# Cross-attention, selective-scan mixer and quantised feed-forward layer over four batches

A Trainium2 kernel in raw Bass, and a series of changes to it. Each change is traced through the code, then its result is given.

Each trip of the B = 4 loop runs 16 attention heads of eight steps, while the jobs and bank uses in JOBS and BANKS slot the mixer, the feed-forward part and the next batch's projections into those steps. The sync engine loads each head's split keys and queries into a ring of four slots in kp and qp, counted on s_slot; pass1 makes the scores whose row maxima DVE takes, and pass2 makes the scores that ACT exponentiates. All other matmuls but those that write ps_o share one PSUM bank, ps_x, whose fills are counted on s_xfull and whose reads are counted on s_xfree. For each of 16 states ACT writes dA, Pool writes dBu from a B row in bc, DVE scans, and Pool (DVE under AFTER) applies the C row, ordered by s_dA, s_dBu, s_scan, s_hc and s_y. The last batch's mixer and feed-forward work runs after the loop under AFTER.

## The inputs

The reference program's inputs, by name, type and shape:

~~~text
x: float32 [4, 256, 256]
ctx_512: float32 [4, 4096, 128]
L0_xattn_Wq: float32 [256, 256]
L0_xattn_Wkv: float32 [512, 128]
L0_xattn_Wo: float32 [256, 256]
L0_attn_in_proj_w: float32 [1024, 256]
L0_attn_conv_w: float32 [512, 1, 4]
L0_attn_conv_b: float32 [512]
L0_attn_x_proj_w: float32 [48, 512]
L0_attn_dt_proj_w: float32 [512, 16]
L0_attn_dt_proj_b: float32 [512]
L0_attn_A_log: float32 [512, 16]
L0_attn_D: float32 [512]
L0_attn_out_proj_w: float32 [256, 512]
L0_ffn_w_gate: float32 [1024, 256]
L0_ffn_w_up: float32 [1024, 256]
L0_ffn_w_down: float32 [256, 1024]
~~~

## The kernel

This version passes the check below. Parts that the changes do not touch are left out, as marked.

~~~python
from contextlib import ExitStack
import concourse.bass as bass
from concourse import mybir
F32 = mybir.dt.float32
BF16 = mybir.dt.bfloat16
ALU = mybir.AluOpType
ACT = mybir.ActivationFunctionType
AX_X = mybir.AxisListType.X
P = 128
B = 4
NQ = 256
NK = 4096
D = 256
DL = 128
NH = 16
DH = D // NH
QT = NQ // P
DT = D // P
KT = NK // P
NC = NK // 512
HG = P // DH
HT = NH // HG
STEPS = KT // 4
UNITS = QT * NC
LEAD = 6
PARTS_K = (0, 0, 0, 1, 1, 2)
PARTS_Q = (0, 1, 2, 0, 1, 0)
SROWS = len(PARTS_K) * DH
MROWS = SROWS + 2
VW = DH + 1
RING = 4
EPS = 1e-5
SPACING = 3.3
E = 2 * D
ET = E // P
NS = 16
NX = 3 * NS
FI = 1024
FT = FI // P
ROUND = 1.5 * 2.0 ** 23
NLN = 3
VSTEPS = 140
NWEIGHTS = 11
LOADS = 2 * len(PARTS_K) * 16
def _timetable():
    banks, jobs = {}, {}
    def bank(h, s, *use):
        banks.setdefault((h, s), []).append(use)
    def job(h, s, *what):
        jobs.setdefault((h, s), []).append(what)
# ... lines 51 to 58 left out
    job(0, 7, "norm_ln", "mix")
    job(1, 0, "norm_rows", "mix")
    bank(1, 1, "xnT", "mix")
    for i, at in enumerate([(1, 3), (1, 7), (2, 1), (2, 3)]):
        bank(*at, "in", i)
    at = iter([(1, 5), (2, 0), (1, 6), (2, 1), (2, 2), (2, 3), (2, 5), (2, 6)])
    for tap in range(4):
        for half in range(2):
            job(*next(at), "tap", tap, half)
    job(3, 1, "silu")
    bank(3, 3, "xproj")
    bank(3, 7, "dt", 0)
    bank(4, 1, "dt", 1)
    job(4, 2, "softplus_nabs")
    job(4, 3, "softplus_exp")
    job(4, 4, "softplus_u")
    job(4, 5, "softplus_ln")
    job(4, 6, "softplus_sum")
    job(5, 1, "start_y")
    for n in range(NS):
        T = 41 + int(SPACING * n)
        job(T // 8, T % 8, "decay", n, 0)
        job((T + 1) // 8, (T + 1) % 8, "decay", n, 1)
        job((T + 1) // 8, (T + 1) % 8, "state", n, 0)
        job((T + 2) // 8, (T + 2) % 8, "state", n, 1)
    job(9, 6, "norm_stats", "att")
    job(9, 7, "norm_ln", "att")
    job(10, 1, "norm_rows", "att")
    bank(10, 3, "xnT", "att")
    bank(11, 3, "q", 0)
    bank(11, 7, "q", 1)
    job(12, 7, "q_parts", 0)
    job(13, 0, "q_parts", 1)
    job(12, 1, "gate_y")
    bank(12, 3, "mixout", 0)
    bank(12, 7, "mixout", 1)
    job(13, 0, "norm_stats", "ffn")
    job(13, 1, "norm_ln", "ffn")
    job(13, 2, "norm_rows", "ffn")
    job(13, 3, "x_scale")
    job(13, 3, "quantise_x", 0)
    job(13, 4, "quantise_x", 1)
    bank(13, 5, "xqT")
    for t, at in enumerate((((13, 7), (14, 1), (14, 1), (14, 3), (14, 3), (14, 5), (14, 5), (14, 6), (14, 7), (15, 1), (15, 3)),
                            ((14, 3), (14, 7), (14, 7), (15, 1), (15, 1), (15, 2), (15, 3), (15, 4), (15, 5), (15, 6), (15, 7)))):
        bank(*at[0], "gate", t, 0)
        bank(*at[1], "up", t, 0)
        bank(*at[2], "gate", t, 1)
        bank(*at[3], "up", t, 1)
        job(*at[4], "h_max", t, 0)
        job(*at[5], "h_max", t, 1)
        job(*at[6], "h_scale", t)
        job(*at[7], "quantise_h", t, 0)
        job(*at[8], "quantise_h", t, 1)
# ... lines 113 to 117 left out
BANKS, JOBS = _timetable()
MIXER = ("in", "xproj", "dt", "mixout", "xqT", "gate", "up", "hT", "down")
MIXER_JOBS = ("take_residual", "tap", "silu", "softplus_nabs", "softplus_exp", "softplus_u", "softplus_ln",
              "softplus_sum", "start_y", "decay", "state", "gate_y", "x_scale", "quantise_x", "h_max",
              "h_scale", "quantise_h")
SETUP, AFTER = "setup", "after"
def beside(h, s):
    return BANKS.get((h, s), []) + JOBS.get((h, s), [])
def _order(table, keep=lambda what: True):
    return [what for h in range(NH) for s in range(STEPS) for what in table.get((h, s), ()) if keep(what)]
K_FIRST = [(0, c) for c in range(NC)] + [(1, c) for c in range(3)]
def k_unit(h):
    return (1, h + 3, 0) if h < 5 else (0, h - 5, 1) if h < 13 else (1, h - 13, 1)
def v_unit(h):
    return (1, h, 0) if h < NC else (0, h - NC, 1)
USES_FIRST = [("sums",), ("xnT", "att"), ("q", 0), ("q", 1)]
# ... lines 134 to 136 left out
USES = _order(BANKS)
USES_LAST = [("proj", 0, 0), ("proj", 0, 1), ("xnT", "mix")] + _order(BANKS, lambda u: u[0] in MIXER)
LAST = [("proj", 0, 0), ("proj", 0, 1)]
# ... lines 140 to 142 left out
NF, NU = len(USES_FIRST), len(USES)
IN_FIRST = {u: i + 1 for i, u in enumerate(USES_FIRST)}
IN_ROUND = {u: i + 1 for i, u in enumerate(USES)}
IN_LAST = {u: i + 1 for i, u in enumerate(USES_LAST)}
def is_(b, part):
    return isinstance(b, str) and b == part
def nth_use(b, use):
    if isinstance(b, str):
        return IN_FIRST[use] if b == SETUP else NF + B * NU + IN_LAST[use]
    return b * NU + (NF + IN_ROUND[use])
def nth(b, per, n, first=0):
    if isinstance(b, str):
        return n if b == SETUP else B * per + first + n
    return b * per + (first + n)
def build(nc, x, ctxT, wqT, wkT, wvT, woR, winT, conv_w, conv_b, xprojT, dtwT, dtb, A_log, Dw, woutT,
          wgT, wuT, wdT, ident, out):
    es = ExitStack()
    with es:
        def sb(name, shape, dt=F32):
            return es.enter_context(nc.sbuf_tensor(name, shape, dt))
        def sem(name):
            return es.enter_context(nc.semaphore(name))
        def flat(t):
            return t[:, :, :].rearrange("p a b -> p (a b)")
# ... lines 167 to 247 left out
        ps_s = es.enter_context(nc.psum_tensor("ps_s", [P, 2, 2, 512], F32))
        ps_m = es.enter_context(nc.psum_tensor("ps_m", [P, 2, 512], F32))
        ps_o = es.enter_context(nc.psum_tensor("ps_o", [P, 512], F32))
        ps_x = es.enter_context(nc.psum_tensor("ps_x", [P, 512], F32))
        px_b = ps_x[:, :].bitcast(BF16)
        bcd = nc.dram_tensor("bc_scratch", [2 * NS, NQ], F32, kind="Internal").ap()
# ... lines 254 to 304 left out
        s_out = sem("result_stored")
        s_gap = sem("between_waits")
        def fill_wait(eng, b, use):
            eng.wait_ge(s_xfree, nth_use(b, use) - 1)
        def full_wait(eng, b, use):
            eng.wait_ge(s_xfull, nth_use(b, use))
        def free_wait(eng, b, use):
            eng.wait_ge(s_xfree, nth_use(b, use))
        def slot_loads(b, h):
            return nth(b, NH // RING * LOADS, (h // RING + 1) * LOADS)
        block = es.enter_context(nc.Block())
        @block.sync
        def _(sp):
            def load_head(h, which=range(len(PARTS_K))):
                slot, t, r = h % RING, (h % NH) // HG, (h % HG) * DH
                for i in which:
                    rows = slice(i * DH, (i + 1) * DH)
                    sp.dma_start(kp[rows, slot, :], kpart[r:r + DH, PARTS_K[i], t, :]).then_inc(s_slot[slot], 16)
                    sp.dma_start(qp[rows, slot, :], qpart[r:r + DH, PARTS_Q[i], t, :]).then_inc(s_slot[slot], 16)
            def load_ctx(batch, kind, c):
                src = ctxT[0:1] if isinstance(batch, int) else ctxT[bass.ds(batch, 1)]
                sp.dma_start(ctx_c[:, "KV".index(kind), :],
                             src[:, :, c * 512:(c + 1) * 512].rearrange("a p n -> (a p) n")).then_inc(s_ctx[kind], 16)
            def load_wo(h):
                sp.dma_start(wo_s[:, (h + 1) % 2, :], woR[h % NH]).then_inc(s_wo[(h + 1) % 2], 16)
            def load_bc(n, which="BC"):
                for k, s_k in enumerate((s_B, s_C)):
                    if "BC"[k] in which:
                        row = bcd[k * NS + n:k * NS + n + 1, :]
                        sp.dma_start(bc[:, n % 2, k, :], row.broadcast_to([P, NQ])).then_inc(s_k[n % 2], 16)
            def rows_of(t):
                return t.rearrange("a (t p) d -> p (a t) d", p=P)
            def mixer_side(b, what, dst):
                if what[0] == "take_residual":
                    sp.dma_start(win_s, winT).then_inc(s_win, 16)
                    sp.dma_start(dtw_s, dtwT).then_inc(s_dtw, 16)
                if what == ("dt", 0):
                    free_wait(sp, b, ("xproj",))
                    sp.dma_start(bcd, dbc[NS:NX, :]).then_inc(s_bcw, 16)
                if what == ("dt", 1):
                    sp.wait_ge(s_bcw, nth(b, 16, 16))
                    load_bc(0)
                    load_bc(1)
                if what[0] == "decay" and 1 <= what[1] < NS - 1 and what[2]:
                    sp.wait_ge(s_dBu, nth(b, NS, what[1]))
                    load_bc(what[1] + 1, "B")
                if what[0] == "state" and 1 <= what[1] < NS - 1 and what[2]:
                    n = what[1] + 1
                    sp.wait_ge(s_hc, nth(b, NS, n - 1))
                    load_bc(n, "C")
                if what == ("down", QT - 1):
                    free_wait(sp, b, ("down", QT - 1))
                    sp.dma_start(rows_of(dst), x2[:, :, :]).then_inc(s_out, 16)
            sp.sem_inc(s_out, 16)
            sp.dma_start(x_next[:, :, :], rows_of(x[0:1])).then_inc(s_x, 16)
            for dst, src in ((id_f, ident), (wq_s, wqT), (wk_s, wkT), (wv_s, wvT), (cw_s, conv_w),
                             (cb_s, conv_b), (xp_s, xprojT), (dtb_s, dtb), (a_s, A_log),
                             (d_s, Dw), (wout_s, woutT)):
                sp.dma_start(dst[:, :] if len(dst.shape) == 2 else dst[:, :, :], src).then_inc(s_w, 16)
            for i, src in enumerate((wgT, wuT, wdT)):
                sp.dma_start(raw[i], src).then_inc(s_raw, 16)
            load_wo(NH - 1)
            load_ctx(0, "K", 0)
            load_ctx(0, "V", 0)
            for i in range(len(K_FIRST)):
                full_wait(sp, SETUP, ("K", i))
                load_ctx(0, "K", K_FIRST[i + 1][1] if i + 1 < len(K_FIRST) else k_unit(0)[1])
                if i < NC:
                    full_wait(sp, SETUP, ("V", i))
                    load_ctx(0, "V", (i + 1) % NC)
            sp.wait_ge(s_klo, NC)
            sp.wait_ge(s_q, QT)
            for h in range(RING - 1):
                load_head(h)
            with sp.Fori(0, B) as b:
                following = sp.snap((b + 1) % B)
                before = sp.snap((b + (B - 1)) % B)
                for h in range(NH):
                    free_wait(sp, b, ("proj", max(h - 1, 0), 1))
                    load_wo(h)
                    for s in range(STEPS):
                        if s == 0:
                            sp.wait_ge(s_s, nth(b, NH * STEPS, h * STEPS + 1))
                            sp.sem_inc(s_gap, 1)
                            if h + RING - 1 == HG:
                                sp.wait_ge(s_klo, nth(b, NH, 5, len(K_FIRST)))
                                sp.sem_inc(s_gap, 1)
                            if h + RING - 1 == NH:
                                sp.wait_ge(s_klo, nth(b, NH, 13, len(K_FIRST)))
                                sp.sem_inc(s_gap, 1)
                                sp.wait_ge(s_q, nth(b, QT, QT, QT))
                                sp.sem_inc(s_gap, 1)
                        if 1 <= s <= len(PARTS_K):
                            load_head(h + RING - 1, [s - 1])
                        for what in beside(h, s):
                            if what[0] in ("K", "V"):
                                unit = k_unit if what[0] == "K" else v_unit
                                _, c, later = unit((h + 1) % NH)
                                full_wait(sp, b, what)
                                load_ctx(following if later or h + 1 == NH else b, what[0], c)
                            if what == ("norm_stats", "mix"):
                                sp.wait_ge(s_taken, nth(b, 1, 1))
                                sp.dma_start(x_next[:, :, :], rows_of(x[bass.ds(following, 1)])).then_inc(s_x, 16)
                            mixer_side(b, what, out[bass.ds(before, 1)])
            for what in LAST:
                mixer_side(AFTER, what, out[B - 1:B])
            sp.wait_ge(s_out, (B + 2) * 16)
        @block.tensor
        def _(pe):
            mm = nc.tensor.matmul
            def transpose_rows(src, ident_t, dst):
                for d in range(DT):
                    for t in range(QT):
                        last = nc.tensor.transpose(dst[:, d * NQ + t * P:d * NQ + (t + 1) * P],
                                                   src[:, t, d * P:(d + 1) * P], ident_t[:, :])
                return last
            def pass1(b, U):
                h, u = U // UNITS, U % UNITS
                slot = h % RING
                if u == 0:
                    pe.wait_ge(s_slot[slot], slot_loads(b, h))
                if not is_(b, SETUP) or U >= 2:
                    pe.wait_ge(s_red, nth(b, NH * UNITS, U - 1))
                t, c = u // NC, u % NC
                mm(ps_m[:, U % 2, :], qp[0:SROWS, slot, t * P:(t + 1) * P], kp[0:SROWS, slot, c * 512:(c + 1) * 512],
                   start=True, stop=True).then_inc(s_m, 1)
            def pass2(b, h, s):
                slot = h % RING
                if s == 0:
                    if h:
                        free_wait(pe, b, ("max", h - 1))
                    else:
                        pe.wait_ge(s_xfree, b * NU + NF)
                for j in range(4):
                    k = 4 * s + j
                    last = mm(ps_s[:, s % 2, j // 2, (j % 2) * NQ:(j % 2 + 1) * NQ],
                              kp[0:MROWS, slot, k * P:(k + 1) * P], qp[0:MROWS, slot, :], start=True, stop=True)
                last.then_inc(s_s, 1)
            def pv(b, T):
                h, s = (T - 1) // STEPS % NH, (T - 1) % STEPS
                pe.wait_ge(s_exp, nth(b, NH * STEPS, T, 1))
                if s == 0:
                    pe.wait_ge(s_oT, nth(b, NH, h + 1))
                for j in range(4):
                    last = mm(ps_o[32 * j:32 * j + VW, 0:NQ], v_all[:, h, 4 * s + j, :],
                              prob[:, s % 2, j * NQ:(j + 1) * NQ], start=(s == 0), stop=(s == STEPS - 1))
                last.then_inc(s_pv, 1)
            def fill(b, use):
# ... lines 453 to 456 left out
                if kind == "K":
                    t = K_FIRST[use[1]][0] if is_(b, SETUP) else k_unit(use[1])[0]
                    pe.wait_ge(s_ctx["K"], nth(b, 16 * NH, 16 * (use[1] + 1), 16 * len(K_FIRST)))
                    fill_wait(pe, b, use)
                    last = mm(ps_x[:, :], wk_s[:, t * P:(t + 1) * P], ctx_c[:, 0, :], start=True, stop=True)
# ... lines 462 to 468 left out
                if kind == "max":
                    pe.wait_ge(s_mrow, 1 if is_(b, SETUP) else nth(b, NH, use[1] + 2))
                    fill_wait(pe, b, use)
                    for t in range(QT):
# ... lines 473 to 480 left out
                if kind == "xnT":
                    pe.wait_ge(s_xn[use[1]], nth(b, 1, 1, use[1] == "att"))
                    fill_wait(pe, b, use)
                    last = transpose_rows(xn, id_f, ps_x)
# ... lines 485 to 528 left out
                if kind == "hT":
                    pe.wait_ge(s_hq, nth(b, 2 * QT, 2 * use[1] + 2))
                    fill_wait(pe, b, use)
                    for i in range(FT):
# ... lines 533 to 552 left out
            with pe.Fori(0, B) as b:
                for h in range(NH):
                    for s in range(STEPS):
                        T = h * STEPS + s
# ... lines 557 to 566 left out
        def _(act):
            f = nc.scalar.activation
            def exp_step(b, s, T):
                act.wait_ge(s_s, nth(b, NH * STEPS, T + 1))
                f(prob[:, s % 2, :], ps_s[:, s % 2, :, :].rearrange("p a b -> p (a b)"), ACT.Exp).then_inc(s_exp, 1)
            def copy_sums(b, h):
                act.wait_ge(s_pv, nth(b, NH * STEPS, h * STEPS + 1))
                f(oT[:, h % 2, :], ps_o[:, 0:NQ], ACT.Copy).then_inc(s_oT, 1)
            def work(b, what):
                kind = what[0]
                if kind == "K":
                    t, c = K_FIRST[what[1]] if is_(b, SETUP) else k_unit(what[1])[:2]
                    full_wait(act, b, what)
                    if not is_(b, SETUP) or what[1]:
                        act.wait_ge(s_klo, nth(b, NH, what[1], len(K_FIRST)))
                    if not is_(b, SETUP) and what[1] in (5, 13):
                        act.wait_ge(s_slot[3], slot_loads(b, what[1] + 2))
                    f(krest[:, :], ps_x[:, :], ACT.Copy)
                    f(kpart[:, 0, t, c * 512:(c + 1) * 512], ps_x[:, :], ACT.Copy).then_inc(s_xfree, 1)
                if kind == "V":
                    t, c = (0, what[1]) if is_(b, SETUP) else v_unit(what[1])[:2]
                    full_wait(act, b, what)
                    f(v_all[:, t * HG:(t + 1) * HG, 4 * c:4 * c + 4, 0:DH].rearrange("p h j d -> p j h d"),
                      ps_x[:, :].rearrange("p (j h d) -> p j h d", j=4, h=HG), ACT.Copy).then_inc(s_xfree, 1)
                if kind == "max":
                    full_wait(act, b, what)
                    f(qp[SROWS:MROWS, (what[1] + 1) % RING, :], px_b[SROWS:MROWS, 0:NQ], ACT.Copy).then_inc(s_xfree, 1)
                if kind == "norm_ln":
                    k = what[1]
                    act.wait_ge(s_var[k], nth(b, 1, 1, k == "att"))
                    f(lnv[:, :], ve[:, :], ACT.Ln).then_inc(s_ln[k], 1)
                    act.wait_ge(s_ln[k], nth(b, 1, 1, k == "att"))
                    f(rstd[:, :], lnv[:, :], ACT.Exp, scale=-0.5).then_inc(s_rstd[k], 1)
                if kind == "xnT":
                    full_wait(act, b, what)
                    f(flat(xnT), ps_x[:, :], ACT.Copy).then_inc(s_xfree, 1)
                if kind == "q":
                    full_wait(act, b, what)
                    f(qrest[:, what[1], :], ps_x[:, 0:NQ], ACT.Copy, scale=DH ** -0.5).then_inc(s_xfree, 1)
                if kind == "in":
                    i = what[1]
                    full_wait(act, b, what)
                    dst = xpad[:, 2 * i:2 * i + 2, 3:] if i < 2 else zs[:, 2 * i - 4:2 * i - 2, :]
                    f(dst, ps_x[:, :].rearrange("p (a b) -> p a b", a=2), ACT.Copy).then_inc(s_xfree, 1)
                if kind == "tap":
                    tap, half = what[1:]
                    if tap == 0:
                        free_wait(act, b, ("in", half))
                    if tap == 3 and half == 0:
                        act.wait_ge(s_conv, nth(b, 3, 1))
                    dst = (xc, delta, u_s, delta)[tap]
                    for e in (2 * half, 2 * half + 1):
                        last = f(dst[:, e, :], xpad[:, e, tap:tap + NQ], ACT.Identity, scale=cw_s[:, e, tap:tap + 1],
                                 bias=cb_s[:, e:e + 1] if tap == 0 else 0.0)
                    last.then_inc(s_tap, 1)
                if kind == "silu":
                    act.wait_ge(s_conv, nth(b, 3, 3))
                    f(xc[:, :, :], xc[:, :, :], ACT.Silu).then_inc(s_silu, 1)
                    free_wait(act, b, ("in", 3))
                    f(zs[:, :, :], zs[:, :, :], ACT.Silu).then_inc(s_silu, 1)
                    nc.scalar.preload_act_table_set("natural_log_exp_and_others")
                if kind == "xproj":
                    full_wait(act, b, what)
                    f(dbc[:, :], ps_x[0:NX, 0:NQ], ACT.Copy).then_inc(s_xfree, 1)
                if kind == "dt":
                    full_wait(act, b, what)
                    for j in range(2):
                        e = 2 * what[1] + j
                        last = f(delta[:, e, :], ps_x[:, j * NQ:(j + 1) * NQ], ACT.Identity, bias=dtb_s[:, e:e + 1])
                    last.then_inc(s_xfree, 1)
                if kind == "softplus_exp":
                    act.wait_ge(s_nabs, nth(b, 1, 1))
                    f(u_s[:, :, :], u_s[:, :, :], ACT.Exp).then_inc(s_se, 1)
                if kind == "softplus_ln":
                    act.wait_ge(s_su, nth(b, 1, 1))
                    f(dA[:, :, :], hs[:, :, :], ACT.Ln).then_inc(s_sl, 1)
                if kind == "decay":
                    n, half = what[1:]
                    if half == 0:
                        if n:
                            act.wait_ge(s_scan, nth(b, 2 * NS, 2 * n - 1))
                        else:
                            act.wait_ge(s_y0, nth(b, 1, 1))
                    elif n:
                        act.wait_ge(s_scan, nth(b, 2 * NS, 2 * n))
                    for e in (2 * half, 2 * half + 1):
                        last = f(dA[:, e, 1:], delta[:, e, 1:], ACT.Exp, scale=a_s[:, e, n:n + 1])
                    last.then_inc(s_dA, 1)
                if kind == "xqT":
                    full_wait(act, b, what)
                    f(flat(f_qT), px_b[:, 0:DT * NQ], ACT.Copy).then_inc(s_xfree, 1)
                if kind == "gate":
                    cols = slice(what[2] * 512, (what[2] + 1) * 512)
                    full_wait(act, b, what)
                    f(f_relu[:, cols], ps_x[:, :], ACT.Relu).then_inc(s_xfree, 1)
                    free_wait(act, b, what)
                    f(f_sq[:, cols], f_relu[:, cols], ACT.Square).then_inc(s_sq, 1)
                if kind == "hT":
                    full_wait(act, b, what)
                    f(flat(f_hT), px_b[:, :], ACT.Copy).then_inc(s_xfree, 1)
            nc.scalar.preload_act_table_set("natural_log_exp_and_others")
            act.wait_ge(s_w, 16 * NWEIGHTS)
            f(a_s[:, :, :], a_s[:, :, :], ACT.Exp).then_inc(s_alog, 1)
            work(SETUP, ("norm_ln", "att"))
            for use in USES_FIRST:
                work(SETUP, use)
            with act.Fori(0, B) as b:
                for h in range(NH):
                    for s in range(STEPS):
                        exp_step(b, s, h * STEPS + s)
                        if s == 0:
                            copy_sums(b, h)
                        for what in beside(h, s):
# ... lines 680 to 684 left out
        def _(pool):
            g = nc.gpsimd
            def input_of(b, n):
                pool.wait_ge(s_B[n % 2], nth(b, NS // 2 * 16, (n // 2 + 1) * 16))
                if n:
                    pool.wait_ge(s_scan, nth(b, 2 * NS, 2 * n))
                g.tensor_tensor(dBu[:, :, :], u_s[:, :, :], bc[:, n % 2, 0:1, :].broadcast_to([P, ET, NQ]),
                                ALU.mult).then_inc(s_dBu, 1)
            def work(b, what):
                kind = what[0]
                if kind == "K_mid":
                    t, c = K_FIRST[what[1]] if is_(b, SETUP) else k_unit(what[1])[:2]
                    cols = slice(c * 512, (c + 1) * 512)
                    pool.wait_ge(s_kmid, nth(b, NH, what[1] + 1, len(K_FIRST)))
                    g.tensor_tensor(kpart[:, 2, t, cols], krest[:, :], kpart[:, 1, t, cols], ALU.subtract).then_inc(s_klo, 1)
                if kind == "tap" and what[1] and what[2]:
                    tap = what[1]
                    pool.wait_ge(s_tap, nth(b, 8, 2 * tap + 2))
                    if tap > 1:
                        pool.wait_ge(s_conv, nth(b, 3, tap - 1))
                    src = (None, delta, u_s, delta)[tap]
                    g.tensor_tensor(flat(xc), flat(xc), flat(src), ALU.add).then_inc(s_conv, 1)
                if kind == "softplus_sum":
                    pool.wait_ge(s_sr, nth(b, 1, 1))
                    g.tensor_tensor(flat(delta), flat(delta), flat(hs), ALU.subtract).then_inc(s_du, 1)
                    pool.wait_ge(s_du, nth(b, 2, 1))
                    g.tensor_tensor(flat(u_s), flat(delta), flat(xc), ALU.mult).then_inc(s_du, 1)
                if kind == "start_y":
                    pool.wait_ge(s_du, nth(b, 2, 2))
                    input_of(b, 0)
                if kind == "state" and what[2]:
                    n = what[1]
                    h_n = states[n % 2]
                    if n + 1 < NS:
                        input_of(b, n + 1)
                    if is_(b, AFTER):
                        return
                    pool.wait_ge(s_C[n % 2], nth(b, NS // 2 * 16, (n // 2 + 1) * 16))
                    pool.wait_ge(s_scan, nth(b, 2 * NS, 2 * n + 2))
                    g.tensor_tensor(h_n[:, :, :], h_n[:, :, :], bc[:, n % 2, 1:2, :].broadcast_to([P, ET, NQ]),
                                    ALU.mult).then_inc(s_hc, 1)
                    pool.wait_ge(s_hc, nth(b, NS, n + 1))
                    if n:
                        pool.wait_ge(s_y, nth(b, NS, n))
                    else:
                        pool.wait_ge(s_y0, nth(b, 1, 1))
                    g.tensor_tensor(flat(y_s), flat(y_s), flat(h_n), ALU.add).then_inc(s_y, 1)
                if kind == "gate_y":
                    pool.wait_ge(s_y, nth(b, NS, NS))
                    pool.wait_ge(s_silu, nth(b, 2, 2))
                    g.tensor_tensor(flat(y_s), flat(y_s), flat(zs), ALU.mult).then_inc(s_yz, 1)
# ... lines 736 to 746 left out
        def _(dve):
# ... lines 748 to 750 left out
            def link(ins):
                chain[0] += 1
                ins.then_inc(s_v, 1)
                dve.wait_ge(s_v, base[0] + chain[0])
            def reduce_unit(b, U):
                h, u = U // UNITS, U % UNITS
                dve.wait_ge(s_m, nth(b, NH * UNITS, U + 1))
                v.tensor_reduce(mx[:, h % 2, u // NC, u % NC:u % NC + 1], ps_m[:, U % 2, :], AX_X, ALU.max).then_inc(s_red, 1)
                if u == UNITS - 1:
                    head_max(b, h)
            def head_max(b, h):
                dve.wait_ge(s_red, nth(b, NH * UNITS, (h + 1) * UNITS))
                link(v.tensor_reduce(negm[:, :], mx[:, h % 2, :, :], AX_X, ALU.max, negate=True))
                if h >= 2:
                    full_wait(dve, b, ("max", h - 2))
                elif h == 1:
                    dve.wait_ge(s_xfull, b * NU + NF)
                link(v.tensor_copy(mrow[:, :, SROWS], negm[:, :]))
                v.tensor_tensor(mrow[:, :, SROWS + 1], negm[:, :], mrow[:, :, SROWS], ALU.subtract).then_inc(s_mrow, 1)
            def quantise(src, dst, scale):
                link(v.tensor_scalar(src, src, scale, ROUND, ALU.mult, ALU.add))
                link(v.tensor_scalar(src, src, ROUND - 128.0, ROUND + 127.0, ALU.max, ALU.min))
                return v.tensor_scalar(dst, src, -ROUND, None, ALU.add)
            def norm_stats(b, k):
                src = {"att": x_next, "mix": xm, "ffn": x2}[k]
                if k == "att":
# ... lines 777 to 787 left out
            def norm_rows(b, k):
                src = {"att": x_next, "mix": xm, "ffn": x2}[k]
                dve.wait_ge(s_rstd[k], nth(b, 1, 1, k == "att"))
                link(v.tensor_tensor(nt[:, :], rstd[:, :], rstd[:, :], ALU.mult))
                link(v.tensor_tensor(nt[:, :], nt[:, :], ve[:, :], ALU.mult))
                link(v.tensor_scalar(nt[:, :], nt[:, :], -0.5, 1.5, ALU.mult, ALU.add))
                link(v.tensor_tensor(rstd[:, :], rstd[:, :], nt[:, :], ALU.mult))
                if k == "att" and not is_(b, SETUP):
                    full_wait(dve, b, ("xnT", "mix"))
                if k == "ffn" and not is_(b, AFTER):
                    full_wait(dve, b, ("xnT", "att"))
                if k == "ffn" and is_(b, AFTER):
                    full_wait(dve, b, ("xnT", "mix"))
                for t in range(QT):
                    last = v.tensor_scalar(xn[:, t, :], src[:, t, :], mv[:, t, 0:1], rstd[:, t:t + 1],
                                           ALU.subtract, ALU.mult)
                return last
            def work(b, what):
# ... lines 806 to 819 left out
                if what == ("norm_rows", "mix"):
                    v.memset(xpad[:, :, 0:3], 0.0)
                    norm_rows(b, "mix").then_inc(s_xn["mix"], 1)
                if what == ("norm_rows", "att"):
                    norm_rows(b, "att").then_inc(s_xn["att"], 1)
                if what == ("norm_rows", "ffn"):
                    norm_rows(b, "ffn").then_inc(s_xn["ffn"], 1)
                if kind == "x_scale":
                    dve.wait_ge(s_xn["ffn"], nth(b, 1, 1))
                    link(v.tensor_reduce(f_am[:, :], xn[:, :, :], AX_X, ALU.max, apply_absolute_value=True))
                    link(v.tensor_scalar(f_am[:, :], f_am[:, :], EPS, None, ALU.max))
# ... lines 831 to 840 left out
                if kind == "K_mid":
# ... lines 842 to 844 left out
                    link(v.tensor_tensor(krest[:, :], krest[:, :], kpart[:, 0, t, cols], ALU.subtract))
                    v.tensor_copy(kpart[:, 1, t, cols], krest[:, :]).then_inc(s_kmid, 1)
                if kind == "q_parts":
                    t = what[1]
                    if not is_(b, SETUP):
                        dve.wait_ge(s_slot[(NH - 1) % RING], slot_loads(b, NH - 1))
                    free_wait(dve, b, ("q", t))
                    link(v.tensor_copy(qpart[:, 0, t, :], qrest[:, t, :]))
                    link(v.tensor_tensor(qrest[:, t, :], qrest[:, t, :], qpart[:, 0, t, :], ALU.subtract))
                    link(v.tensor_copy(qpart[:, 1, t, :], qrest[:, t, :]))
                    v.tensor_tensor(qpart[:, 2, t, :], qrest[:, t, :], qpart[:, 1, t, :], ALU.subtract).then_inc(s_q, 1)
                if kind == "softplus_nabs":
                    free_wait(dve, b, ("dt", 1))
# ... lines 858 to 871 left out
                if kind == "state":
                    n, half = what[1:]
                    h_n, span = states[n % 2], slice(half * E, (half + 1) * E)
                    dve.wait_ge(s_dA, nth(b, 2 * NS, 2 * n + half + 1))
                    if half == 0:
                        dve.wait_ge(s_dBu, nth(b, NS, n + 1))
                        if n >= 2:
                            dve.wait_ge(s_y, nth(b, NS, n - 1))
                    v.tensor_tensor_scan(flat(h_n)[:, span], flat(dA)[:, span], flat(dBu)[:, span], 0.0,
                                         ALU.mult, ALU.add).then_inc(s_scan, 1)
                    if half and is_(b, AFTER):
                        dve.wait_ge(s_C[n % 2], nth(b, NS // 2 * 16, (n // 2 + 1) * 16))
                        dve.wait_ge(s_scan, nth(b, 2 * NS, 2 * n + 2))
                        v.tensor_tensor(h_n[:, :, :], h_n[:, :, :], bc[:, n % 2, 1:2, :].broadcast_to([P, ET, NQ]),
                                        ALU.mult).then_inc(s_hc, 1)
                        dve.wait_ge(s_hc, nth(b, NS, n + 1))
                        if n:
                            dve.wait_ge(s_y, nth(b, NS, n))
                        v.tensor_tensor(flat(y_s), flat(y_s), flat(h_n), ALU.add).then_inc(s_y, 1)
                if kind == "mixout":
                    t = what[1]
                    full_wait(dve, b, what)
                    v.tensor_tensor(x2[:, t, :], xm[:, t, :], ps_x[:, 0:D], ALU.add).then_inc(s_xfree, 1)
                if kind == "up":
                    t, c = what[1:]
                    cols = slice(c * 512, (c + 1) * 512)
                    dve.wait_ge(s_sq, nth(b, 2 * QT, 2 * t + c + 1))
                    if t:
                        dve.wait_ge(s_hq, nth(b, 2 * QT, 2 * t + c - 1))
                    full_wait(dve, b, what)
                    v.tensor_tensor(f_h[:, cols], f_sq[:, cols], ps_x[:, :], ALU.mult).then_inc(s_xfree, 1)
                if kind == "h_max":
                    t, c = what[1:]
                    free_wait(dve, b, ("up", t, c))
                    link(v.tensor_reduce(f_hm2[:, t, c:c + 1], f_h[:, c * 512:(c + 1) * 512], AX_X, ALU.max,
                                         apply_absolute_value=True))
                if kind == "h_scale":
                    tt = slice(what[1], what[1] + 1)
# ... lines 910 to 914 left out
                if kind == "quantise_h":
                    t, c = what[1:]
                    cols = slice(c * 512, (c + 1) * 512)
                    if t and c == 0:
                        full_wait(dve, b, ("hT", t - 1))
                    quantise(f_h[:, cols], f_hq[:, cols], f_m[:, t:t + 1]).then_inc(s_hq, 1)
                if kind == "down":
                    t = what[1]
# ... lines 923 to 931 left out
            norm_stats(SETUP, "att")
            norm_rows(SETUP, "att").then_inc(s_xn["att"], 1)
            dve.wait_ge(s_w, 16 * NWEIGHTS)
            link(v.tensor_copy(id_b[:, :], id_f[:, :]))
# ... lines 936 to 940 left out
            last.then_inc(s_tot, 1)
            full_wait(dve, SETUP, ("sums",))
            link(v.tensor_scalar(wmean[:, :], ps_x[:, 0:3], 1.0 / (FI * D), EPS, ALU.mult, ALU.max))
            link(v.reciprocal(winv[:, :], wmean[:, :]))
# ... lines 945 to 959 left out
            with dve.Fori(0, B) as b:
                base[0] = b * VSTEPS + before
                for h in range(NH):
                    for s in range(STEPS):
                        T = h * STEPS + s
# ... lines 965 to 975 left out
def kernel(**inputs):
# ... lines 977 to 979 left out
    a = {k.replace("L0_", ""): np.asarray(w) for k, w in inputs.items()}
    def rows(w, n):
        return np.ascontiguousarray(w.reshape(n, P, -1).transpose(1, 0, 2))
    wo = np.zeros((NH, P, D + 1), np.float32)
# ... lines 984 to 1009 left out
    aps = {k: nc.dram_tensor(f"in_{k}", w.shape, mybir.dt.from_np(w.dtype), kind="ExternalInput").ap()
           for k, w in arrays.items()}
    out = nc.dram_tensor("out_0", (B, NQ, D), F32, kind="ExternalOutput").ap()
# ... lines 1013 to 1016 left out
~~~

## The check

Each version is built for the chip and then run in the instruction-level simulator with its race detector on. The run must end, and the outputs must be finite and agree with the reference within bounds. A version can fail by a data race (a PSUM bank conflict among them), a semaphore race, a deadlock, NaN or inf, wrong values, a read of memory that it has not written, or a refusal by the build. The simulator fills memory that was never written with NaN and refuses most reads of bytes that still belong to an earlier tile.

## Change 1, to the kernel above

~~~diff
--- before.py
+++ after.py
@@ -345,11 +345,10 @@
                     sp.wait_ge(s_bcw, nth(b, 16, 16))
                     load_bc(0)
                     load_bc(1)
-                if what[0] == "decay" and 1 <= what[1] < NS - 1 and what[2]:
-                    sp.wait_ge(s_dBu, nth(b, NS, what[1]))
-                    load_bc(what[1] + 1, "B")
                 if what[0] == "state" and 1 <= what[1] < NS - 1 and what[2]:
                     n = what[1] + 1
+                    sp.wait_ge(s_dBu, nth(b, NS, n - 1))
+                    load_bc(n, "B")
                     sp.wait_ge(s_hc, nth(b, NS, n - 1))
                     load_bc(n, "C")
                 if what == ("down", QT - 1):
~~~

The change moves the load of the next B row into bc from the second-half "decay" job to the second-half "state" job, just ahead of the C row's load, with the same s_dBu count. Two things are to be checked: whether every s_B wait in input_of can be met in the sync engine's new order, and whether each B load starts only after the dBu product that read that half of bc.

`load_bc` puts row n in half n % 2 of bc, and rows 0 and 1 are loaded at ("dt", 1). At "state" m, second half, for m = 1 to 14, the sync engine waits s_dBu at m, loads B row m + 1, waits s_hc at m and loads C row m + 1. Pool issues product k inside "state" k - 1, so s_dBu = m comes from "state" m - 2 (from "start_y" when m is 1), and s_hc = m comes from "state" m - 1. Those states use B rows up to m and C rows up to m - 1, all loaded by earlier sync jobs. Each parity gets eight B loads a trip, matching `(n // 2 + 1) * 16`. Every s_B wait can be met.

B row n overwrites the half last read by product n - 2. Product 0 makes the trip's s_dBu count 1, so product n - 2 makes it n - 1. `nth(b, NS, n - 1)` asks for exactly that number, and Pool's increment comes when the product completes. Each load starts after the reader of its half.

Verdict: it passes the check.

Result: the version passed the check.

## Change 2, on top of change 1

~~~diff
--- before.py
+++ after.py
@@ -65,7 +65,7 @@
     for tap in range(4):
         for half in range(2):
             job(*next(at), "tap", tap, half)
-    job(3, 1, "silu")
+    job(3, 0, "silu")
     bank(3, 3, "xproj")
     bank(3, 7, "dt", 0)
     bank(4, 1, "dt", 1)
@@ -87,20 +87,20 @@
     bank(10, 3, "xnT", "att")
     bank(11, 3, "q", 0)
     bank(11, 7, "q", 1)
-    job(12, 7, "q_parts", 0)
-    job(13, 0, "q_parts", 1)
+    job(12, 4, "q_parts", 0)
+    job(12, 5, "q_parts", 1)
     job(12, 1, "gate_y")
     bank(12, 3, "mixout", 0)
     bank(12, 7, "mixout", 1)
-    job(13, 0, "norm_stats", "ffn")
-    job(13, 1, "norm_ln", "ffn")
-    job(13, 2, "norm_rows", "ffn")
-    job(13, 3, "x_scale")
-    job(13, 3, "quantise_x", 0)
-    job(13, 4, "quantise_x", 1)
-    bank(13, 5, "xqT")
-    for t, at in enumerate((((13, 7), (14, 1), (14, 1), (14, 3), (14, 3), (14, 5), (14, 5), (14, 6), (14, 7), (15, 1), (15, 3)),
-                            ((14, 3), (14, 7), (14, 7), (15, 1), (15, 1), (15, 2), (15, 3), (15, 4), (15, 5), (15, 6), (15, 7)))):
+    job(13, 1, "norm_stats", "ffn")
+    job(13, 2, "norm_ln", "ffn")
+    job(13, 3, "norm_rows", "ffn")
+    job(13, 4, "x_scale")
+    job(13, 5, "quantise_x", 0)
+    job(13, 6, "quantise_x", 1)
+    bank(13, 7, "xqT")
+    for t, at in enumerate((((14, 1), (14, 2), (14, 3), (14, 4), (14, 4), (14, 6), (14, 6), (14, 7), (15, 0), (15, 1), (15, 3)),
+                            ((14, 7), (15, 1), (15, 0), (15, 2), (15, 3), (15, 4), (15, 4), (15, 5), (15, 5), (15, 5), (15, 6)))):
         bank(*at[0], "gate", t, 0)
         bank(*at[1], "up", t, 0)
         bank(*at[2], "gate", t, 1)
@@ -315,12 +315,12 @@
         block = es.enter_context(nc.Block())
         @block.sync
         def _(sp):
-            def load_head(h, which=range(len(PARTS_K))):
+            def load_head(h):
                 slot, t, r = h % RING, (h % NH) // HG, (h % HG) * DH
-                for i in which:
+                for i, (pk, pq) in enumerate(zip(PARTS_K, PARTS_Q)):
                     rows = slice(i * DH, (i + 1) * DH)
-                    sp.dma_start(kp[rows, slot, :], kpart[r:r + DH, PARTS_K[i], t, :]).then_inc(s_slot[slot], 16)
-                    sp.dma_start(qp[rows, slot, :], qpart[r:r + DH, PARTS_Q[i], t, :]).then_inc(s_slot[slot], 16)
+                    sp.dma_start(kp[rows, slot, :], kpart[r:r + DH, pk, t, :]).then_inc(s_slot[slot], 16)
+                    sp.dma_start(qp[rows, slot, :], qpart[r:r + DH, pq, t, :]).then_inc(s_slot[slot], 16)
             def load_ctx(batch, kind, c):
                 src = ctxT[0:1] if isinstance(batch, int) else ctxT[bass.ds(batch, 1)]
                 sp.dma_start(ctx_c[:, "KV".index(kind), :],
@@ -335,7 +335,7 @@
             def rows_of(t):
                 return t.rearrange("a (t p) d -> p (a t) d", p=P)
             def mixer_side(b, what, dst):
-                if what[0] == "take_residual":
+                if what == ("norm_rows", "mix"):
                     sp.dma_start(win_s, winT).then_inc(s_win, 16)
                     sp.dma_start(dtw_s, dtwT).then_inc(s_dtw, 16)
                 if what == ("dt", 0):
@@ -373,7 +373,7 @@
                     load_ctx(0, "V", (i + 1) % NC)
             sp.wait_ge(s_klo, NC)
             sp.wait_ge(s_q, QT)
-            for h in range(RING - 1):
+            for h in range(RING):
                 load_head(h)
             with sp.Fori(0, B) as b:
                 following = sp.snap((b + 1) % B)
@@ -382,19 +382,6 @@
                     free_wait(sp, b, ("proj", max(h - 1, 0), 1))
                     load_wo(h)
                     for s in range(STEPS):
-                        if s == 0:
-                            sp.wait_ge(s_s, nth(b, NH * STEPS, h * STEPS + 1))
-                            sp.sem_inc(s_gap, 1)
-                            if h + RING - 1 == HG:
-                                sp.wait_ge(s_klo, nth(b, NH, 5, len(K_FIRST)))
-                                sp.sem_inc(s_gap, 1)
-                            if h + RING - 1 == NH:
-                                sp.wait_ge(s_klo, nth(b, NH, 13, len(K_FIRST)))
-                                sp.sem_inc(s_gap, 1)
-                                sp.wait_ge(s_q, nth(b, QT, QT, QT))
-                                sp.sem_inc(s_gap, 1)
-                        if 1 <= s <= len(PARTS_K):
-                            load_head(h + RING - 1, [s - 1])
                         for what in beside(h, s):
                             if what[0] in ("K", "V"):
                                 unit = k_unit if what[0] == "K" else v_unit
@@ -405,6 +392,15 @@
                                 sp.wait_ge(s_taken, nth(b, 1, 1))
                                 sp.dma_start(x_next[:, :, :], rows_of(x[bass.ds(following, 1)])).then_inc(s_x, 16)
                             mixer_side(b, what, out[bass.ds(before, 1)])
+                    sp.wait_ge(s_s, nth(b, NH * STEPS, (h + 1) * STEPS))
+                    sp.sem_inc(s_gap, 1)
+                    if h + RING == HG:
+                        sp.wait_ge(s_klo, nth(b, NH, 5, len(K_FIRST)))
+                    if h + RING == NH:
+                        sp.wait_ge(s_klo, nth(b, NH, 13, len(K_FIRST)))
+                        sp.sem_inc(s_gap, 1)
+                        sp.wait_ge(s_q, nth(b, QT, QT, QT))
+                    load_head(h + RING)
             for what in LAST:
                 mixer_side(AFTER, what, out[B - 1:B])
             sp.wait_ge(s_out, (B + 2) * 16)
@@ -623,7 +619,6 @@
                     f(xc[:, :, :], xc[:, :, :], ACT.Silu).then_inc(s_silu, 1)
                     free_wait(act, b, ("in", 3))
                     f(zs[:, :, :], zs[:, :, :], ACT.Silu).then_inc(s_silu, 1)
-                    nc.scalar.preload_act_table_set("natural_log_exp_and_others")
                 if kind == "xproj":
                     full_wait(act, b, what)
                     f(dbc[:, :], ps_x[0:NX, 0:NQ], ACT.Copy).then_inc(s_xfree, 1)
@@ -663,7 +658,6 @@
                 if kind == "hT":
                     full_wait(act, b, what)
                     f(flat(f_hT), px_b[:, :], ACT.Copy).then_inc(s_xfree, 1)
-            nc.scalar.preload_act_table_set("natural_log_exp_and_others")
             act.wait_ge(s_w, 16 * NWEIGHTS)
             f(a_s[:, :, :], a_s[:, :, :], ACT.Exp).then_inc(s_alog, 1)
             work(SETUP, ("norm_ln", "att"))
@@ -895,8 +889,6 @@
                     t, c = what[1:]
                     cols = slice(c * 512, (c + 1) * 512)
                     dve.wait_ge(s_sq, nth(b, 2 * QT, 2 * t + c + 1))
-                    if t:
-                        dve.wait_ge(s_hq, nth(b, 2 * QT, 2 * t + c - 1))
                     full_wait(dve, b, what)
                     v.tensor_tensor(f_h[:, cols], f_sq[:, cols], ps_x[:, :], ALU.mult).then_inc(s_xfree, 1)
                 if kind == "h_max":
~~~

The change retimes silu, q_parts and the feed-forward jobs, loads whole heads RING ahead, moves the win_s load, and drops two table preloads and the s_hq wait in "up". Two things are to be checked: whether load_head(h + RING) reads finished kpart and qpart into a slot no longer in use, and whether quantise_h has finished reading f_h before the next "up" writes those columns.

After head h the sync engine waits s_s at (h + 1) * 8, all eight pass2 steps, which follow that head's pass1 maxima; load_head(h + 4) then writes slot h % 4. Heads 8 to 15 load from h = 4 on, after s_klo reaches 11 + 5 = 16 in the first trip: K_FIRST and k_unit 0 to 4 complete group 1. Next-batch heads load from h = 12 on, after s_klo 24 (k_unit 5 to 12) and s_q 4. q_parts, at (12, 4) and (12, 5), waits for head 15's load, issued after head 11. Sources are finished and slots free.

quantise_h (0, 0) and (0, 1) stand at (14, 7) and (15, 0), "up" (1, 0) and (1, 1) at (15, 1) and (15, 2). The vector queue is strict FIFO, and quantise_h (0, 1) waits out two `link` calls behind the last read of columns 0 to 511. For columns 512 to 1023, full_wait of "up" (1, 1) needs ps_x refilled; fill_wait holds that until "up" (1, 0), queued behind quantise_h (0, 1), raises s_xfree. Reads precede both writes.

Verdict: it passes the check.

Result: the version passed the check.

## Change 3, on top of change 2

~~~diff
--- before.py
+++ after.py
@@ -65,7 +65,7 @@
     for tap in range(4):
         for half in range(2):
             job(*next(at), "tap", tap, half)
-    job(3, 0, "silu")
+    job(3, 1, "silu")
     bank(3, 3, "xproj")
     bank(3, 7, "dt", 0)
     bank(4, 1, "dt", 1)
@@ -92,15 +92,15 @@
     job(12, 1, "gate_y")
     bank(12, 3, "mixout", 0)
     bank(12, 7, "mixout", 1)
-    job(13, 1, "norm_stats", "ffn")
-    job(13, 2, "norm_ln", "ffn")
-    job(13, 3, "norm_rows", "ffn")
-    job(13, 4, "x_scale")
-    job(13, 5, "quantise_x", 0)
-    job(13, 6, "quantise_x", 1)
-    bank(13, 7, "xqT")
-    for t, at in enumerate((((14, 1), (14, 2), (14, 3), (14, 4), (14, 4), (14, 6), (14, 6), (14, 7), (15, 0), (15, 1), (15, 3)),
-                            ((14, 7), (15, 1), (15, 0), (15, 2), (15, 3), (15, 4), (15, 4), (15, 5), (15, 5), (15, 5), (15, 6)))):
+    job(13, 0, "norm_stats", "ffn")
+    job(13, 1, "norm_ln", "ffn")
+    job(13, 2, "norm_rows", "ffn")
+    job(13, 3, "x_scale")
+    job(13, 3, "quantise_x", 0)
+    job(13, 4, "quantise_x", 1)
+    bank(13, 5, "xqT")
+    for t, at in enumerate((((13, 7), (14, 1), (14, 1), (14, 3), (14, 3), (14, 5), (14, 5), (14, 6), (14, 7), (15, 1), (15, 3)),
+                            ((14, 3), (14, 7), (14, 7), (15, 1), (15, 1), (15, 2), (15, 3), (15, 4), (15, 5), (15, 6), (15, 7)))):
         bank(*at[0], "gate", t, 0)
         bank(*at[1], "up", t, 0)
         bank(*at[2], "gate", t, 1)
@@ -335,7 +335,7 @@
             def rows_of(t):
                 return t.rearrange("a (t p) d -> p (a t) d", p=P)
             def mixer_side(b, what, dst):
-                if what == ("norm_rows", "mix"):
+                if what[0] == "take_residual":
                     sp.dma_start(win_s, winT).then_inc(s_win, 16)
                     sp.dma_start(dtw_s, dtwT).then_inc(s_dtw, 16)
                 if what == ("dt", 0):
@@ -345,10 +345,11 @@
                     sp.wait_ge(s_bcw, nth(b, 16, 16))
                     load_bc(0)
                     load_bc(1)
+                if what[0] == "decay" and 1 <= what[1] < NS - 1 and what[2]:
+                    sp.wait_ge(s_dBu, nth(b, NS, what[1]))
+                    load_bc(what[1] + 1, "B")
                 if what[0] == "state" and 1 <= what[1] < NS - 1 and what[2]:
                     n = what[1] + 1
-                    sp.wait_ge(s_dBu, nth(b, NS, n - 1))
-                    load_bc(n, "B")
                     sp.wait_ge(s_hc, nth(b, NS, n - 1))
                     load_bc(n, "C")
                 if what == ("down", QT - 1):
~~~

The change returns silu, the feed-forward jobs, the win_s load and the B-row load to their earlier places, leaving q_parts, whole-head loading and the "up" branch as they are. Two things are to be checked: whether each "up" with t = 1 writes f_h only after quantise_h for t = 0 is known to have read it, and whether the load at "take_residual" writes win_s only when its storage is free.

The timetable puts quantise_h (0, 0) at (14, 6) and bank "up" (1, 0) at (14, 7). Inside `quantise` two calls go through `link`, but the last, `v.tensor_scalar(dst, src, -ROUND, None, ALU.add)`, reads f_h columns 0 to 511 and only raises s_hq; the vector engine does not wait for it. At (14, 7) the vector engine's loop takes bank "up" (1, 0) before the job quantise_h (0, 1), so "up" (1, 0) also runs ahead of the links of quantise_h (0, 1).

"up" (1, 0) waits s_sq at 3 in the first trip, from the Square of gate (1, 0) at (14, 3), and s_xfull for its own fill. Neither count includes the s_hq increment. Its tensor_tensor then writes f_h columns 0 to 511. The vector page says a next op that is not held starts before the earlier one has finished, so place in the queue is no proof. Only the second `link` is known complete, and the write of f_h races the final read.

The win_s load at "take_residual" counts on s_win and s_dtw, neither of which the "up" branch waits on, so it does not order this pair.

Verdict: it fails with a data race.

Result: the version failed with a data race.

~~~text
RaceCondition: Single-core race (core 0)
WRITE(xbuf) without proper synchronization with prior op READ(xbuf) which is DVE instruction #581, but this WRITE is only synchronized with DVE instructions through #580.
Prior Instruction I-8330 : DVE TensorScalarPtr wait:S[vector_step]>=R[DVE_tmp_8327] out=[dt.bfloat16@delta_set:[[2048, 128], [1, 512]]] in=[dt.float32@xbuf_set:[[1036, 128], [1, 512]], -12582912] op0=AluOpType.add reverse0=False op1=AluOpType.bypass reverse1=False apply_transpose=False is_tensor_scalar_addr=False is_scalar_tensor_tensor=False is_tensor_tensor_scan=False negate_second_output=False  update:S[hidden_quantised]++1
[cut]
~~~

## Change 4, on top of change 2

~~~diff
--- before.py
+++ after.py
@@ -345,10 +345,11 @@
                     sp.wait_ge(s_bcw, nth(b, 16, 16))
                     load_bc(0)
                     load_bc(1)
+                if what[0] == "decay" and 1 <= what[1] < NS - 1 and what[2]:
+                    sp.wait_ge(s_dBu, nth(b, NS, what[1]))
+                    load_bc(what[1] + 1, "B")
                 if what[0] == "state" and 1 <= what[1] < NS - 1 and what[2]:
                     n = what[1] + 1
-                    sp.wait_ge(s_dBu, nth(b, NS, n - 1))
-                    load_bc(n, "B")
                     sp.wait_ge(s_hc, nth(b, NS, n - 1))
                     load_bc(n, "C")
                 if what == ("down", QT - 1):
~~~

The change moves the load of the next B row into bc from the second-half "state" job back to the second-half "decay" job, with an equal s_dBu count, and leaves the C row's load in place. Two things are to be checked: whether the s_dBu count covers the last read of the bc half being overwritten, and whether the sync engine's waits on s_dBu and s_hc can all be met in this order.

At "decay" m, second half, for m = 1 to 14, the sync engine waits s_dBu at `nth(b, NS, what[1])`, which is 16b + m, and loads B row m + 1 into half (m + 1) % 2 of bc. That half held row m - 1, read by product m - 1 in input_of. Product 0 makes the trip's count 1, so product m - 1 makes it m. The product of row m reads the other half. The count covers the last read of the bytes being overwritten.

With T = 41 + int(3.3 m), this job stands at T + 1 and the second half of "state" m at T + 2, so the waits run s_dBu at m, then s_hc at m. The first is raised by the product in Pool's "state" m - 2, or "start_y" for m = 1. The second is raised in "state" m - 1, which needs B row m, loaded at "decay" m - 1, and C row m - 1, loaded at "state" m - 2; rows 0 and 1 come at ("dt", 1). Each wait rests on loads already issued, so all can be met.

Verdict: it passes the check.

Result: the version passed the check.

## Change 5, on top of change 2

~~~diff
--- before.py
+++ after.py
@@ -65,7 +65,7 @@
     for tap in range(4):
         for half in range(2):
             job(*next(at), "tap", tap, half)
-    job(3, 0, "silu")
+    job(3, 1, "silu")
     bank(3, 3, "xproj")
     bank(3, 7, "dt", 0)
     bank(4, 1, "dt", 1)
@@ -92,15 +92,15 @@
     job(12, 1, "gate_y")
     bank(12, 3, "mixout", 0)
     bank(12, 7, "mixout", 1)
-    job(13, 1, "norm_stats", "ffn")
-    job(13, 2, "norm_ln", "ffn")
-    job(13, 3, "norm_rows", "ffn")
-    job(13, 4, "x_scale")
-    job(13, 5, "quantise_x", 0)
-    job(13, 6, "quantise_x", 1)
-    bank(13, 7, "xqT")
-    for t, at in enumerate((((14, 1), (14, 2), (14, 3), (14, 4), (14, 4), (14, 6), (14, 6), (14, 7), (15, 0), (15, 1), (15, 3)),
-                            ((14, 7), (15, 1), (15, 0), (15, 2), (15, 3), (15, 4), (15, 4), (15, 5), (15, 5), (15, 5), (15, 6)))):
+    job(13, 0, "norm_stats", "ffn")
+    job(13, 1, "norm_ln", "ffn")
+    job(13, 2, "norm_rows", "ffn")
+    job(13, 3, "x_scale")
+    job(13, 3, "quantise_x", 0)
+    job(13, 4, "quantise_x", 1)
+    bank(13, 5, "xqT")
+    for t, at in enumerate((((13, 7), (14, 1), (14, 1), (14, 3), (14, 3), (14, 5), (14, 5), (14, 6), (14, 7), (15, 1), (15, 3)),
+                            ((14, 3), (14, 7), (14, 7), (15, 1), (15, 1), (15, 2), (15, 3), (15, 4), (15, 5), (15, 6), (15, 7)))):
         bank(*at[0], "gate", t, 0)
         bank(*at[1], "up", t, 0)
         bank(*at[2], "gate", t, 1)
@@ -335,7 +335,7 @@
             def rows_of(t):
                 return t.rearrange("a (t p) d -> p (a t) d", p=P)
             def mixer_side(b, what, dst):
-                if what == ("norm_rows", "mix"):
+                if what[0] == "take_residual":
                     sp.dma_start(win_s, winT).then_inc(s_win, 16)
                     sp.dma_start(dtw_s, dtwT).then_inc(s_dtw, 16)
                 if what == ("dt", 0):
@@ -345,10 +345,11 @@
                     sp.wait_ge(s_bcw, nth(b, 16, 16))
                     load_bc(0)
                     load_bc(1)
+                if what[0] == "decay" and 1 <= what[1] < NS - 1 and what[2]:
+                    sp.wait_ge(s_dBu, nth(b, NS, what[1]))
+                    load_bc(what[1] + 1, "B")
                 if what[0] == "state" and 1 <= what[1] < NS - 1 and what[2]:
                     n = what[1] + 1
-                    sp.wait_ge(s_dBu, nth(b, NS, n - 1))
-                    load_bc(n, "B")
                     sp.wait_ge(s_hc, nth(b, NS, n - 1))
                     load_bc(n, "C")
                 if what == ("down", QT - 1):
@@ -619,6 +620,7 @@
                     f(xc[:, :, :], xc[:, :, :], ACT.Silu).then_inc(s_silu, 1)
                     free_wait(act, b, ("in", 3))
                     f(zs[:, :, :], zs[:, :, :], ACT.Silu).then_inc(s_silu, 1)
+                    nc.scalar.preload_act_table_set("natural_log_exp_and_others")
                 if kind == "xproj":
                     full_wait(act, b, what)
                     f(dbc[:, :], ps_x[0:NX, 0:NQ], ACT.Copy).then_inc(s_xfree, 1)
@@ -658,6 +660,7 @@
                 if kind == "hT":
                     full_wait(act, b, what)
                     f(flat(f_hT), px_b[:, :], ACT.Copy).then_inc(s_xfree, 1)
+            nc.scalar.preload_act_table_set("natural_log_exp_and_others")
             act.wait_ge(s_w, 16 * NWEIGHTS)
             f(a_s[:, :, :], a_s[:, :, :], ACT.Exp).then_inc(s_alog, 1)
             work(SETUP, ("norm_ln", "att"))
~~~

The change returns silu, the feed-forward jobs, the win_s load and the B-row load to earlier places and restores both table preloads, leaving q_parts, whole-head loading and "up" unchanged. Two things are to be checked: whether each B load into bc follows the dBu product that read that half, and whether quantise_h's reads of f_h for t = 0 are ordered before the "up" writes for t = 1.

At "decay" m, second half, the sync engine waits s_dBu at m of the trip's 16 and loads B row m + 1 into half (m + 1) % 2. That half's last reader is product m - 1, which takes the count to m, product 0 having made it 1. Each B load follows the product that read its half.

f_h holds 1024 columns and "up" with t = 1 reuses them. quantise_h (0, 0) stands at (14, 6). Its first two operations are waited out by `link`; the third reads f_h columns 0 to 511 into f_hq and raises s_hq with no wait after it. Bank "up" (1, 0) is now at (14, 7), where the vector engine's loop takes it before the job quantise_h (0, 1), so the links of quantise_h (0, 1) come too late to help. The branch waits s_sq at 3 in the first trip, raised for gate (1, 0) from (14, 3), and s_xfull; neither stands for the third operation. Per the vector page, a next op that is not held starts before its predecessor finishes. The tensor_tensor writes f_h columns 0 to 511 unordered with that read, a data race.

Verdict: it fails with a data race.

Result: the version failed with a data race.

~~~text
RaceCondition: Single-core race (core 0)
WRITE(xbuf) without proper synchronization with prior op READ(xbuf) which is DVE instruction #581, but this WRITE is only synchronized with DVE instructions through #580.
Prior Instruction I-8333 : DVE TensorScalarPtr wait:S[vector_step]>=R[DVE_tmp_8330] out=[dt.bfloat16@delta_set:[[2048, 128], [1, 512]]] in=[dt.float32@xbuf_set:[[1036, 128], [1, 512]], -12582912] op0=AluOpType.add reverse0=False op1=AluOpType.bypass reverse1=False apply_transpose=False is_tensor_scalar_addr=False is_scalar_tensor_tensor=False is_tensor_tensor_scan=False negate_second_output=False  update:S[hidden_quantised]++1
[cut]
~~~

## Change 6, on top of change 2

~~~diff
--- before.py
+++ after.py
@@ -586,7 +586,7 @@
                 if kind == "max":
                     full_wait(act, b, what)
                     f(qp[SROWS:MROWS, (what[1] + 1) % RING, :], px_b[SROWS:MROWS, 0:NQ], ACT.Copy).then_inc(s_xfree, 1)
-                if kind == "norm_ln":
+                if kind == "norm_stats":
                     k = what[1]
                     act.wait_ge(s_var[k], nth(b, 1, 1, k == "att"))
                     f(lnv[:, :], ve[:, :], ACT.Ln).then_inc(s_ln[k], 1)
@@ -638,11 +638,9 @@
                     n, half = what[1:]
                     if half == 0:
                         if n:
-                            act.wait_ge(s_scan, nth(b, 2 * NS, 2 * n - 1))
+                            act.wait_ge(s_scan, nth(b, NS, n))
                         else:
                             act.wait_ge(s_y0, nth(b, 1, 1))
-                    elif n:
-                        act.wait_ge(s_scan, nth(b, 2 * NS, 2 * n))
                     for e in (2 * half, 2 * half + 1):
                         last = f(dA[:, e, 1:], delta[:, e, 1:], ACT.Exp, scale=a_s[:, e, n:n + 1])
                     last.then_inc(s_dA, 1)
@@ -660,7 +658,7 @@
                     f(flat(f_hT), px_b[:, :], ACT.Copy).then_inc(s_xfree, 1)
             act.wait_ge(s_w, 16 * NWEIGHTS)
             f(a_s[:, :, :], a_s[:, :, :], ACT.Exp).then_inc(s_alog, 1)
-            work(SETUP, ("norm_ln", "att"))
+            work(SETUP, ("norm_stats", "att"))
             for use in USES_FIRST:
                 work(SETUP, use)
             with act.Fori(0, B) as b:
~~~

The change runs the scalar engine's Ln and Exp for rstd at "norm_stats" instead of "norm_ln", and replaces the s_scan waits of both "decay" halves by one at half 0 with another count. Two things are to be checked: whether that s_scan count shows that the scans reading dA have finished before each half is rewritten, and whether the s_var wait can be met at "norm_stats" on every path.

"state" n raises s_scan twice, so it grows by 2 * NS = 32 a trip and stands at 128 after four trips. The scans of state 0 in the AFTER pass raise it to 129 and 130. Half h of a scan reads the two rows of dA that "decay" half h writes. The new wait `nth(b, NS, n)` counts 16 a trip: under AFTER and n = 1 it asks for 4 * 16 + 1 = 65, which was met inside the loop.

So after "decay" (0, 0) has written `dA[:, e, 1:]` for e = 0 and 1, following s_y0 at 5, "decay" (1, 0) passes its wait at once and writes the same rows. No wait shows the first write complete or scan (0, 0) past its read: a race on dA, and on a chip the scan can read state 1's decay. Half 1 has lost its wait altogether, but "decay" (1, 1) comes later on the queue.

The s_var wait keeps its count and stands at the "norm_stats" entries, of those printed (9, 6) and (13, 1), and in the renamed setup call; the break is on dA.

Verdict: it fails with a data race.

Result: the version failed with a data race.

~~~text
RaceCondition: Single-core race (core 0)
WRITE(wbuf) without proper synchronization with prior op WRITE(wbuf) which is Activation instruction #1359, but this WRITE is only synchronized with Activation instructions through #1358.
Prior Instruction I-5560 : ACT Activation wait:S[y_started]>=5 out=[dt.float32@wbuf_set+1:[[2048, 128], [1, 255]]] in=[dt.float32@delta_set+1:[[1024, 128], [1, 255]], 0, dt.float32@a_s_set:[[64, 128], [1, 1]], 0] func=ActivationFunctionType.Exp 
Current Instruction I-5565 : ACT Activation wait:S[states_ready]>=65 out=[dt.float32@wbuf_set+1:[[2048, 128], [1, 255]]] in=[dt.float32@delta_set+1:[[1024, 128], [1, 255]], 0, dt.float32@a_s_set+1:[[64, 128], [1, 1]], 0] func=ActivationFunctionType.Exp 
~~~
